# A change to a kernel

A Trainium2 kernel in raw Bass for eight cores. Each change is traced through the code before it is run; then its result is given, and at the end why.

## The inputs

From the reference program:

~~~python
kernel_name = 'mk_seq_postln_d4_jaxref_r8_7d17a3'
~~~

The reference program's inputs, by name, type and shape, before any split over the cores:

~~~text
L0_attn_x: float32 [16, 256, 128]
L0_attn_Wq: float32 [128, 128]
L0_attn_bq: float32 [128]
L0_attn_Wdown: float32 [128, 32]
L0_attn_bdown: float32 [32]
L0_attn_Wup: float32 [32, 256]
L0_attn_bup: float32 [256]
L0_attn_Wout: float32 [128, 128]
L0_attn_bout: float32 [128]
L0_ffn_wg1: float32 [128, 32]
L0_ffn_bg1: float32 [32]
L0_ffn_wg2: float32 [32, 8]
L0_ffn_w_in: float32 [8, 128, 256]
L0_ffn_w_out: float32 [8, 256, 128]
L1_attn_w_down_q: float32 [64, 128]
L1_attn_w_down_kv: float32 [64, 128]
L1_attn_w_up_q: float32 [1024, 64]
L1_attn_w_up_k: float32 [1024, 64]
L1_attn_w_up_v: float32 [1024, 64]
L1_attn_w_out: float32 [128, 1024]
L1_attn_ln_scale: float32 [128]
L1_attn_ln_bias: float32 [128]
L1_ffn_g_shared: float32 [128]
L1_ffn_W1_s: float32 [2, 128, 512]
L1_ffn_b1_s: float32 [2, 512]
L1_ffn_W2_s: float32 [2, 512, 128]
L1_ffn_b2_s: float32 [2, 128]
L1_ffn_g_routed: float32 [128]
L1_ffn_W1_r: float32 [8, 128, 512]
L1_ffn_b1_r: float32 [8, 512]
L1_ffn_W2_r: float32 [8, 512, 128]
L1_ffn_b2_r: float32 [8, 128]
L1_ffn_centroids: float32 [128, 8]
L2_attn_in_proj_w: float32 [512, 128]
L2_attn_conv_w: float32 [256, 4]
L2_attn_conv_b: float32 [256]
L2_attn_x_proj_w: float32 [40, 256]
L2_attn_dt_proj_w: float32 [256, 8]
L2_attn_dt_proj_b: float32 [256]
L2_attn_A_log: float32 [256, 16]
L2_attn_D: float32 [256]
L2_attn_out_proj_w: float32 [128, 256]
L2_ffn_shared_w1: float32 [512, 128]
L2_ffn_shared_w2: float32 [128, 512]
L2_ffn_experts_w1: float32 [8, 512, 128]
L2_ffn_experts_w2: float32 [8, 128, 512]
L2_ffn_gate_w: float32 [8, 128]
L3_attn_Wq: float32 [128, 128]
L3_attn_bq: float32 [128]
L3_attn_Wk: float32 [128, 128]
L3_attn_bk: float32 [128]
L3_attn_Wv: float32 [128, 128]
L3_attn_bv: float32 [128]
L3_attn_Wo: float32 [128, 128]
L3_attn_bo: float32 [128]
L3_ffn_w_gate: float32 [352, 128]
L3_ffn_w_up: float32 [352, 128]
L3_ffn_w_down: float32 [128, 352]
~~~

## The kernel

This version passes the check below. Parts that the changes do not touch are left out, as marked.

~~~python
from collections import namedtuple
from contextlib import ExitStack
import concourse.bass as bass
from concourse import mybir
F32, F32R, BF16 = mybir.dt.float32, mybir.dt.float32r, mybir.dt.bfloat16
ALU = mybir.AluOpType
ACT = mybir.ActivationFunctionType
AX = mybir.AxisListType
P = 128
NCORES = 8
SEQS, T, D = 16, 256, 128
S = SEQS // NCORES
NTOK = S * T
KC = T // P
NTILE = NTOK // P
# ... lines 16 to 21 left out
class Room(ExitStack):
# ... lines 23 to 25 left out
    def __call__(self, name, shape, dt=F32):
        return self.enter_context(self.nc.sbuf_tensor(f"{self.tag}_{name}", shape, dt, side=self.side))
class Chain:
    def __init__(self, eng, sem):
        self.eng, self.sem, self.k = eng, sem, 0
    def __call__(self, ins):
        self.k += 1
        ins.then_inc(self.sem, 1)
# ... lines 34 to 38 left out
class Tail:
# ... lines 40 to 42 left out
        self.cols = slice(s * T, (s + 1) * T)
        def sem(name):
            return prog.semaphore(f"{room.tag}_{name}{s}")
# ... lines 46 to 70 left out
    def act(self, act):
        act.wait_ge(self.xt_ps, 1)
        act.activation(self.prog.XH[:, self.cols], self.turn_ps, ACT.Copy).then_inc(self.xh_kept, 1)
# ... lines 74 to 120 left out
class Program:
    def __init__(self, nc, ins, out):
        self.nc, self.ins, self.out = nc, ins, out
        self.group_sems = []
    def build(self):
        nc = self.nc
        with ExitStack() as c:
# ... lines 128 to 130 left out
            self.idF = c.enter_context(nc.sbuf_tensor("idF", [P, P], F32))
            self.id2 = c.enter_context(nc.sbuf_tensor("id2", [P, P], F32))
            self.mhalf = c.enter_context(nc.sbuf_tensor("mhalf", [P, 8], F32))
            self.still = c.enter_context(nc.sbuf_tensor("still", [P, T], BF16))
# ... lines 135 to 202 left out
    def norm_stats(self, link, y, st, mv, ve, n, eps):
        v = self.nc.vector
        for t in range(n):
            ins = v.bn_stats(st[:, t, :], y[:, t, :])
# ... lines 207 to 209 left out
        for t in range(n):
            ins = v.bn_aggr(mv[:, t, :], st[:, t, :])
# ... lines 212 to 214 left out
    def load_x(self, first):
# ... lines 216 to 220 left out
        def sync(sp):
            sp.dma_start(xt_in, I["xt"]).then_inc(xt_loaded, 16)
            first.sync(sp)
            sp.dma_start(self.idF[:], I["ident"]).then_inc(self.ident_loaded, 16)
# ... lines 225 to 231 left out
        def scalar(act):
            first.scalar(act, 0)
            act.wait_ge(xt_loaded, 16)
            act.activation(self.XH[:], xt_in, ACT.Copy).then_inc(self.x_high, 1)
# ... lines 236 to 242 left out
    def head_attention(self, sb):
        nc, I, ps = self.nc, self.ins, self.ps
        H, DH, DL = 16, 8, 32
        SCALE = 1.0 / float(DH) ** 0.5
        def sem(name):
            return self.semaphore("a0_" + name)
# ... lines 249 to 267 left out
        def setup_scalar(act, part):
            if part == 0:
                act.dma_start(w_in[:], I["a0_w"]).then_inc(w_loaded, 16)
            else:
                act.wait_ge(up_loaded, 16)
                act.activation(uh[:], up_in[:], ACT.Copy).then_inc(up_high, 1)
# ... lines 274 to 283 left out
        def main(load):
# ... lines 285 to 292 left out
            bA, bB, bC, bD = ([ps[4 * s + n] for s in range(S)] for n in range(4))
# ... lines 294 to 318 left out
            def gpsimd(pool, ahead):
                load.gpsimd(pool)
                for s in range(S):
                    for k in range(2):
                        pool.wait_ge(products[s], k + 1)
                        pool.tensor_tensor(qkv[s][:, k, :], rope_t[s][:, 2 * k, :], rope_t[s][:, 2 * k + 1, :],
                                           ALU.add).then_inc(qk_done[s], 1)
# ... lines 326 to 334 left out
            def scalar(act, ahead):
                load.scalar(act)
                act.wait_ge(tables_loaded, TABLES)
                for s in range(S):
                    act.wait_ge(lat_ps[s], 1)
                    act.activation(lat_h[s][:], bB[s][0:DL, 0:T], ACT.Identity, bias=vec[0:DL, 2:3]).then_inc(lat_half[s], 1)
                for s in range(S):
                    for t in range(KC):
# ... lines 343 to 346 left out
                        act.activation(key_view(n), tok[n][:, D:2 * D].rearrange("p (g d) -> p g d", g=H),
                                       ACT.Copy).then_inc(tok_kept, 1)
                for s in range(S):
                    act.wait_ge(v_ps[s], 1)
                    act.activation(qkv[s][:, 2, :], bB[s][:, T:2 * T], ACT.Identity, bias=vec[:, 5:6]).then_inc(v_done[s], 1)
                ahead(act, slice(0, 1))
                for n in SHIFTED:
                    act.wait_ge(shifted, at(SHIFTED, n))
                    act.activation(pe_[:, n, :, :], s_[:, n, :, :], ACT.Exp, scale=SCALE).then_inc(exp_done, 1)
                    if n == SHIFTED[-2]:
                        ahead(act, slice(1, None))
                for s in range(S):
                    act.wait_ge(ont_ps[s], 1)
                    act.activation(ot[s][:], bB[s][:, 0:T], ACT.Copy).then_inc(ont_kept[s], 1)
                for s in range(S):
                    tail[s].act(act)
            def tensor(pe, ahead):
# ... lines 364 to 369 left out
                def latents():
# ... lines 371 to 379 left out
                    for s in range(S):
                        nc.tensor.matmul(bB[s][0:DL, 0:T], down_h, x_parts(s)[1], start=False, stop=True).then_inc(lat_ps[s], 1)
# ... lines 382 to 384 left out
                def raised(s, r, out):
                    cols = slice(r * D, (r + 1) * D)
                    return mm3(nc, out, uh[:, cols], ul[:, cols], lat_h[s][:], lat_l[s][:])
                def keys(s):
                    pe.wait_ge(lat_split[s], 1)
                    raised(s, 0, bC[s][:, 0:T])
                    raised(s, 1, bC[s][:, T:2 * T]).then_inc(k_ps[s], 1)
# ... lines 392 to 447 left out
                for s in range(S):
                    raised(s, 2, bB[s][:, T:2 * T]).then_inc(v_ps[s], 1)
# ... lines 450 to 464 left out
            def vector(dve, ahead):
# ... lines 466 to 470 left out
                for s in range(S):
                    dve.wait_ge(lat_half[s], 1)
                    v.scalar_tensor_tensor(lat_l[s][:], bB[s][0:DL, 0:T], vec[0:DL, 2:3], lat_h[s][:].bitcast(F32),
                                           ALU.add, ALU.subtract).then_inc(lat_split[s], 1)
                def rope(s, k):
# ... lines 476 to 479 left out
                    v.scalar_tensor_tensor(rope_t[s][:, 2 * k + 1, :], bank[s][:, T:2 * T], vec[:, 3 * k + 1:3 * k + 2],
                                           sin, ALU.add, ALU.mult).then_inc(products[s], 1)
# ... lines 482 to 507 left out
                def pv_products(n):
                    dve.wait_ge(exp_done, at(SHIFTED, n))
                    v.tensor_reduce(den[:, n, :], pe_[:, n, :, :], AX.X, ALU.add).then_inc(dchain, 1)
# ... lines 511 to 517 left out
                    else:
# ... lines 519 to 521 left out
                        v.tensor_reduce(out_view(n), prod[:, n, :].rearrange("p (h d g) -> p h d g", h=H, d=DH), AX.X,
                                        ALU.add).then_inc(dchain, 1)
# ... lines 524 to 561 left out
    def mixture(self, sb, router, act_fn, n_shared, ht, rms=False, biases=False, turned=True,
                high_by="scalar"):
        nc, I, ps, tag = self.nc, self.ins, self.ps, sb.tag
        NR = 8
# ... lines 566 to 568 left out
        NB = NTOK
# ... lines 570 to 576 left out
        GK = 32
# ... lines 578 to 580 left out
        def sem(name):
            return self.semaphore(f"{tag}_{name}")
        wr_in, wrh, wrl = sb("wr_in", [P, R]), sb("wrh", [P, R], F32R), sb("wrl", [P, R], F32R)
        rank = sb("rank", [P, NR])
        sel = sb("sel", [2 * GK, NR * P], F32R)
# ... lines 586 to 608 left out
        def setup_scalar(act):
            for e in range(EARLY):
                act.wait_ge(first_loaded[e], 16)
                act.activation(w_h[:, e, :], w_in[:, e, :], ACT.Copy).then_inc(first_high, 1)
# ... lines 613 to 615 left out
            act.activation(wrh[:], wr_in[:], ACT.Copy).then_inc(wr_high, 1)
# ... lines 617 to 622 left out
        def setup_gpsimd(pool):
            pool.dma_start(sel[:], I[f"{tag}_sel"]).then_inc(sel_loaded, 16)
# ... lines 625 to 638 left out
        def main():
# ... lines 640 to 646 left out
            if rms:
                st, mv, ve, rs, xn = (sb("st", [P, NTILE, 6]), sb("mv", [P, NTILE, 2]), sb("ve", [P, NTILE]),
                                      sb("rs", [P, NTILE]), sb("xn", [P, NTILE, D]))
                RH, RL = sb("RH", [P, 2, NB], F32R), sb("RL", [P, 2, NB], F32R)
# ... lines 651 to 688 left out
            def gpsimd(pool, ahead):
# ... lines 690 to 693 left out
                if rms:
                    pool.wait_ge(sse, 1)
                    pool.tensor_tensor(rs[:], ve[:], self.mhalf[:, 0:NTILE], ALU.pow).then_inc(rrs, 1)
                for e in range(NE):
# ... lines 698 to 700 left out
                    if acc_count(r) > 1 and 0 <= r < NR - 1:
                        pool.wait_ge(o_read, r + 1)
                        pool.wait_ge(acc_done, acc_count(r) - 1)
                        pool.tensor_tensor(acc[:], acc[:], tmp[:, r % 2, :], ALU.add).then_inc(acc_done, 1)
# ... lines 705 to 709 left out
            def scalar(act, ahead):
                def split(e):
# ... lines 712 to 715 left out
                    act.activation(w_h[:, e % WR, :], w_in[:, e % RAW, :], ACT.Copy).then_inc(w_high, 1)
# ... lines 717 to 719 left out
                def score():
                    act.wait_ge(shifted, 1)
                    act.activation(te[:], ta[:], ACT.Sigmoid if router == "sigmoid" else ACT.Exp).then_inc(exp_done, 1)
                if router != "mlp":
                    score()
                if rms:
                    act.wait_ge(rnt_ps, 1)
                    for g in range(2):
                        act.activation(RH[:, g, :], ps[bG][:], ACT.Copy, scale=gains[:, g:g + 1]).then_inc(rh_done, 1)
                for k in range(NU):
# ... lines 730 to 737 left out
                    if rounded_by_scalar(k):
# ... lines 739 to 741 left out
                        act.activation(hh[:, k % HR, :], hidden, ACT.Copy).then_inc(h_high_act, 1)
                    if k == GT:
                        act.wait_ge(gt_ps, 1)
                        act.activation(gst[:], ps[bR][0:2 * GK, :], ACT.Copy).then_inc(gt_high, 1)
                    for r in range(NR):
                        if gate_at(r) == k:
# ... lines 748 to 750 left out
                            act.activation(gsb[:, r % GB, :], ps[bG][:], ACT.Copy).then_inc(gbc_kept, 1)
# ... lines 752 to 754 left out
                    if n_shared and k == n_shared * ht + LAG - 1:
# ... lines 756 to 759 left out
                        act.activation(acc[:], ps[bO[0]][:], ACT.Copy).then_inc(acc_done, 1)
# ... lines 761 to 763 left out
            def tensor(pe, ahead):
# ... lines 765 to 795 left out
                def gate(r):
# ... lines 797 to 802 left out
                    nc.tensor.matmul(ps[bG][:], sel[:, r * P:(r + 1) * P], gst[:], start=True, stop=True).then_inc(gbc_ps, 1)
# ... lines 804 to 853 left out
                def turn_out(s, src, stop):
                    for t in range(KC):
                        cols = slice(s * T + t * P, s * T + (t + 1) * P)
# ... lines 857 to 869 left out
            def vector(dve, ahead):
# ... lines 871 to 916 left out
                def gated(r):
# ... lines 918 to 923 left out
                    if r == NR - 1:
                        for s in range(S):
                            cols = slice(s * T, (s + 1) * T)
                            v.tensor_tensor(out[:, cols], src[:, cols], gsb[:, r % GB, cols], ALU.mult).then_inc(last_gated, 1)
# ... lines 928 to 940 left out
                if rms:
                    link(self.norm_stats(link, self.X, st, mv, ve[:], NTILE, 1.1920929e-07))
                    link(v.tensor_tensor(st[:, :, 0], mv[:, :, 0], mv[:, :, 0], ALU.mult))
                    v.tensor_tensor(ve[:], ve[:], st[:, :, 0], ALU.add).then_inc(sse, 1)
# ... lines 945 to 994 left out
    def latent_attention(self, sb):
        nc, I, ps = self.nc, self.ins, self.ps
# ... lines 997 to 1011 left out
        def sem(name):
            return self.semaphore("a1_" + name)
# ... lines 1014 to 1017 left out
        sel_in, sel = sb("sel_in", [P, 2 * P]), sb("sel", [P, 2 * P], F32R)
# ... lines 1019 to 1027 left out
        def setup_scalar(act):
            for n in range(NUP):
                act.wait_ge(up_loaded[n], 16)
                act.activation(UH[:, n, :], up_in[:, n, :], ACT.Copy).then_inc(up_high, 1)
            act.wait_ge(loaded, 80)
            act.activation(wdh[:], wd_in[:], ACT.Copy).then_inc(wd_high, 1)
# ... lines 1034 to 1047 left out
        def main():
# ... lines 1049 to 1051 left out
            RT, NP = 4, 6
# ... lines 1053 to 1108 left out
            def gpsimd(pool, ahead):
                pool.wait_ge(ve_done, 1)
                pool.tensor_tensor(rs[:], ve[:], self.mhalf[:, 0:NTILE], ALU.pow).then_inc(rs_done, 1)
                for c in range(STEPS):
                    for r in range(2) if c < NG else ():
                        m = 2 * c + r
                        pool.wait_ge(rt_done, m + 1)
                        if m >= RT:
                            pool.wait_ge((qlow_done, klow_done)[r], (m - RT) // 2 + 1)
                            if r:
                                pool.wait_ge(hi_done, m - RT + 1)
                        pool.tensor_tensor(qk[:, m % RT, :], rt[:, m % RT, 0:T], rt[:, m % RT, T:2 * T], ALU.add).then_inc(add_done, 1)
# ... lines 1121 to 1137 left out
            def scalar(act, ahead):
                for i in range(S):
                    act.wait_ge(hf_done, i + 1)
                    act.activation(hh[:, i * T:(i + 1) * T], hf[:, i * T:(i + 1) * T], ACT.Copy).then_inc(hh_done, 1)
                for i in range(S):
                    act.wait_ge(c_ps, i + 1)
                    act.activation(C[:, :, i * T:(i + 1) * T], ps[bLAT[i]][:].rearrange("p (r t) -> p r t", r=2),
                                   ACT.Copy).then_inc(ch_done, 1)
                def exp(n):
# ... lines 1147 to 1149 left out
                    act.activation(pt[:, n % NP, :], ps[bST[n % 2]][:], ACT.Exp, scale=SCALE).then_inc(exp_done, 1)
                def high(g, r):
# ... lines 1152 to 1155 left out
                    act.activation((QH, KH)[r][:, g % RQK, :], qk[:, m % RT, :], ACT.Copy).then_inc(hi_done, 1)
                def turned(w):
# ... lines 1158 to 1162 left out
                    act.activation(ot[:, j:j + 2, :], ps[bOT[w]][:].rearrange("p (j t) -> p j t", j=2),
                                   ACT.Copy).then_inc(ot_kept, 1)
                for c in range(STEPS):
# ... lines 1166 to 1174 left out
                    if batch_at(c) is not None:
# ... lines 1176 to 1179 left out
                        act.activation(nm[:, b % 2, :], ps[bM][:, 0:T], ACT.Copy).then_inc(nm_kept, 1)
                    for i, k, half in values_at(c):
                        act.wait_ge(v_ps, values_before(i, k, half) + 1)
                        if i:
                            act.wait_ge(pv_done, (half + 1) * H // 2)
                        bank = bMISC if i else bPV[k]
                        act.activation(va[:, k, half * 8:(half + 1) * 8, 0:DH], ps[bank][:].rearrange("p (h d) -> p h d", d=DH),
                                       ACT.Copy).then_inc(v_kept, 1)
# ... lines 1188 to 1202 left out
            def tensor(pe, ahead):
# ... lines 1204 to 1210 left out
                for i in range(S):
                    pe.wait_ge(hl_done, i + 1)
                    cols = slice(i * T, (i + 1) * T)
# ... lines 1214 to 1217 left out
                def project(g, r):
# ... lines 1219 to 1223 left out
                    cols, col = slice(i * T, (i + 1) * T), slice(j * P, (j + 1) * P)
                    for sw in range(2):
                        out = ps[bQK[r]][:, sw * T:(sw + 1) * T]
                        nc.tensor.matmul(out, UH[:, 2 * r + sw, col], C[:, r, cols], start=True, stop=False)
                        m = nc.tensor.matmul(out, UL[:, 2 * r + sw, col], C[:, r, cols], start=False, stop=True)
                    m.then_inc(qk_ps, 1)
                def values(i, k, half):
                    if i:
                        pe.wait_ge(v_kept, values_before(i, k, half))
                        pe.wait_ge(ot_kept, issued["turns"])
                    elif half:
# ... lines 1235 to 1239 left out
                    t, col = slice(i * T + k * P, i * T + (k + 1) * P), slice(half * 512, (half + 1) * 512)
# ... lines 1241 to 1255 left out
                def turn_maxima(b):
                    pe.wait_ge(max_done, HPB * (b + 1))
                    for t in range(KC):
                        m = nc.tensor.transpose(ps[bM][:, t * P:(t + 1) * P], negm[:, b % 2, t, :], self.idF[:])
                    m.then_inc(nm_ps, 1)
                def scores(g):
# ... lines 1262 to 1267 left out
                    for u, rows in enumerate(HEAD_ROWS):
                        nc.tensor.matmul(ps[bST[u]][:].rearrange("p (k t) -> p k t", k=KC), sel[rows, g % 2 * P:(g % 2 + 1) * P],
                                         nm[rows, b % 2, :].unsqueeze(1).broadcast_to([P // 2, KC, T]), start=True, stop=False)
                    for k in range(KC):
                        kt, cols = slice(k * P, (k + 1) * P), slice(k * T, (k + 1) * T)
                        for kk, qq in ((KH, QH), (KL, QH), (KH, QL)):
                            last = k == KC - 1 and qq is QL
                            for u, rows in enumerate(HEAD_ROWS):
                                m = nc.tensor.matmul(ps[bST[u]][:, cols], kk[rows, j, kt], qq[rows, j, :], start=False, stop=last)
# ... lines 1277 to 1291 left out
                def turn_heads(w):
# ... lines 1293 to 1296 left out
                    elif w == LAST_TURNS[0]:
# ... lines 1298 to 1303 left out
                    for e in range(2):
                        j = 2 * w % NJ + e
                        for t in range(KC):
                            m = nc.tensor.transpose(ps[bOT[w]][:, e * T + t * P:e * T + (t + 1) * P],
                                                    o[:, t, 2 * j:2 * j + 2, :].rearrange("p h d -> p (h d)"), self.idF[:])
# ... lines 1309 to 1323 left out
                for c in range(STEPS):
# ... lines 1325 to 1347 left out
                    for i, k, half in values_at(c):
                        values(i, k, half)
# ... lines 1350 to 1364 left out
            def vector(dve, ahead):
                v = nc.vector
                link = Chain(dve, chain)
                self.norm_stats(link, self.X, st, mv, ve[:], NTILE, LN_EPS).then_inc(ve_done, 1)
                dve.wait_ge(rs_done, 1)
                for t in range(NTILE):
# ... lines 1371 to 1373 left out
                for i in range(S):
                    cols = slice(i * T, (i + 1) * T)
                    v.tensor_scalar(hf[:, cols], ps[bPRE][:, cols], ln[:, 0:1], ln[:, 1:2], ALU.mult, ALU.add).then_inc(hf_done, 1)
                for i in range(S):
                    cols = slice(i * T, (i + 1) * T)
                    dve.wait_ge(hh_done, i + 1)
                    v.tensor_tensor(hl[:, cols], hf[:, cols], hh[:, cols].bitcast(F32), ALU.subtract).then_inc(hl_done, 1)
                for i in range(S):
                    cols = slice(i * T, (i + 1) * T)
                    dve.wait_ge(ch_done, i + 1)
                    for r, rows in enumerate(LO_ROWS):
                        m = v.tensor_tensor(C[rows, r, cols], ps[bLAT[i]][rows, r * T:(r + 1) * T],
                                            C[rows, r, cols].bitcast(F32), ALU.subtract)
                    m.then_inc(cl_done, 1)
                def product(g, r):
                    m = 2 * g + r
                    dve.wait_ge(qk_ps, m + 1)
                    if m >= RT:
                        dve.wait_ge(add_done, m - RT + 1)
                    v.tensor_tensor(rt[:, m % RT, :], ps[bQK[r]][:], cs[:], ALU.mult).then_inc(rt_done, 1)
                def q_low(g):
                    dve.wait_ge(hi_done, 2 * g + 1)
                    v.tensor_tensor(QL[:, g % RQK, :], qk[:, 2 * g % RT, :], QH[:, g % RQK, :].bitcast(F32),
# ... lines 1397 to 1403 left out
                def normalise(g):
                    i, j = divmod(g, NJ)
# ... lines 1406 to 1416 left out
                def quantise(n):
                    k, part = divmod(n, PIECES)
                    def scaled(ins):
                        ins.then_inc(fw_scale, 1)
# ... lines 1421 to 1462 left out
                tail[1].dve_stats(dve, link)
                tail[1].dve_norm(dve)
                tail[1].dve_low(dve)
            return Engines(sync, gpsimd, scalar, tensor, vector)
        return setup, main
    def selective_scan(self, sb):
        nc, I, ps = self.nc, self.ins, self.ps
# ... lines 1470 to 1476 stand in the diff
        w_in, wh, wl = sb("w_in", [P, 4 * P]), sb("wh", [P, 4 * P], F32R), sb("wl", [P, 4 * P], F32R)
        xp_w, dt_w, out_w = sb("xp_w", [P, NCH, P]), sb("dt_w", [P, NCH * P]), sb("out_w", [P, NCH, D])
        sel = sb("sel", [64, 2 * NST * P], F32R)
        cw, cvec, a_log, am = sb("cw", [P, NCH, KCONV]), sb("cvec", [P, NCH, 3]), sb("a_log", [P, NCH, NST]), sb("a", [P, NCH, NST])
        w_loaded, loaded, sel_loaded, w_high = (sem("weights_loaded"), sem("constants_loaded"), sem("selectors_loaded"),
                                                sem("weights_high"))
        loads = ((xp_w, "m2_xp"), (dt_w, "m2_dt"), (out_w, "m2_out"), (cw, "m2_cw"), (cvec, "m2_cvec"), (a_log, "m2_alog"))
# ... lines 1484 to 1487 left out
        def setup_scalar(act):
            act.wait_ge(w_loaded, 16)
            act.activation(wh[:], w_in[:], ACT.Copy).then_inc(w_high, 1)
        def selectors_gpsimd(pool):
            pool.dma_start(sel[:], I["m2_sel"]).then_inc(sel_loaded, 16)
# ... lines 1493 to 1496 left out
            pool.wait_ge(sel_loaded, 16)
        setup = (Engines(setup_sync, setup_gpsimd, setup_scalar, idle, idle),
                 Engines(idle, selectors_gpsimd, idle, idle, idle))
        def main():
            sz, xt, delta, dx, cv = (sb(n, [P, NCH, NB]) for n in ("sz", "xt", "delta", "dx", "cv"))
            bc, bc_hi, dbl = sb("bc", [64, NB], F32R), sb("bc_hi", [64, NB], F32R), sb("dbl", [P, NB])
# ... lines 1503 to 1511 stand in the diff
            dbl_ps, dt_kept, bc_kept, bc_low, dp_ps = (sem("bcdt_ready"), sem("dt_kept"), sem("bc_high"), sem("bc_low"),
                                                       sem("dt_ready"))
            ab_done, en_done, rl_done, lw_done, dx_done = (sem("abs_done"), sem("exp_done"), sem("relu_done"), sem("ln_done"),
                                                           sem("delta_ready"))
            b_ps, c_ps, c_kept = sem("b_broadcast"), sem("c_broadcast"), sem("c_kept")
# ... lines 1517 to 1522 stand in the diff
            def gpsimd(pool, ahead):
                ahead(pool)
                for q in range(NQ):
                    n = q // NCH
                    pool.wait_ge(h_done, q + 1)
                    pool.wait_ge(c_kept, n + 1)
                    if q >= RC:
                        pool.wait_ge(sum_done, q - RC + 1)
                    pool.tensor_tensor(hc[:, q % RC, :], h[:, q % RH, :], cs[:, n % 2, :], ALU.mult).then_inc(hc_done, 1)
                for s in range(S):
                    tail[s].pool(pool)
            def scalar(act, ahead):
                for k in range(NCH):
                    act.wait_ge(xz_ps, NCH + k + 1)
                    act.activation(sz[:, k, :], ps[bZ[k]][:], ACT.Silu).then_inc(sz_done, 1)
                for k in range(NCH):
                    act.wait_ge(conv_done, k + 1)
                    act.activation(xt[:, k, :], cv[:, k, :], ACT.Silu, bias=cvec[:, k, 0:1]).then_inc(xt_done, 1)
                act.wait_ge(dbl_ps, 1)
                act.activation(dbl[DT, :], ps[bDBL][DT, :], ACT.Copy).then_inc(dt_kept, 1)
# ... lines 1543 to 1548 stand in the diff
                    act.activation(ab[:, k, :], ps[bDP[k]][:], ACT.Abs, bias=cvec[:, k, 1:2]).then_inc(ab_done, 1)
                for k in range(NCH):
                    act.wait_ge(ab_done, k + 1)
                    act.activation(en[:, k, :], ab[:, k, :], ACT.Exp, scale=-1.0).then_inc(en_done, 1)
                for k in range(NCH):
                    act.activation(rl[:, k, :], ps[bDP[k]][:], ACT.Relu, bias=cvec[:, k, 1:2]).then_inc(rl_done, 1)
                for k in range(NCH):
                    act.wait_ge(en_done, k + 1)
# ... lines 1557 to 1575 stand in the diff
                for bank, k in ((bX[0], 0), (bX[1], 1), (bZ[0], 2), (bZ[1], 3)):
                    s = slice(k * P, (k + 1) * P)
                    mm3(nc, ps[bank][:], wh[:, s], wl[:, s], self.XH[:], self.XL[:]).then_inc(xz_ps, 1)
                ahead(pe)
                for k in range(NCH):
                    pe.wait_ge(xt_done, k + 1)
                    m = nc.tensor.matmul(ps[bDBL][:], xp_w[:, k, :], xt[:, k, :], start=(k == 0), stop=(k == NCH - 1))
                m.then_inc(dbl_ps, 1)
                pe.wait_ge(dt_kept, 1)
                for k in range(NCH):
# ... lines 1586 to 1597 stand in the diff
                                     stop=True).then_inc(c_ps, 1)
# ... lines 1599 to 1608 stand in the diff
                for s in range(S):
                    tail[s].pe_residual()
                for s in range(S):
                    pe.wait_ge(y_done, s + 1)
                    for t in range(KC):
                        for k in range(NCH):
                            m = nc.tensor.matmul(tail[s].out_ps[:, t * P:(t + 1) * P],
# ... lines 1616 to 1618 left out
                self.keep_running(ps[bB[0]], 12)
                for s in range(S):
                    tail[s].pe(pe)
                self.keep_running(ps[bB[0]], 8)
            def vector(dve, ahead):
                v = nc.vector
                link = Chain(dve, chain)
                for k in range(NCH):
# ... lines 1627 to 1629 left out
                    for back in range(1, KCONV):
                        w = cw[:, k, KCONV - 1 - back:KCONV - back]
                        m = v.scalar_tensor_tensor(dst[:, :, back:], src[:, :, 0:T - back], w, dst[:, :, back:], ALU.mult, ALU.add)
# ... lines 1633 to 1636 left out
                dve.wait_ge(bc_kept, 1)
                v.tensor_tensor(bc[32:64, :], ps[bDBL][32:64, :], bc_hi[32:64, :].bitcast(F32), ALU.subtract).then_inc(bc_low, 1)
                for k in range(NCH):
                    dve.wait_ge(en_done, k + 1)
                    v.tensor_scalar(one[:, k, :], en[:, k, :], 1.0, 1.0, ALU.add, ALU.subtract).then_inc(one_done, 1)
                for k in range(NCH):
                    dve.wait_ge(rl_done, k + 1)
                    v.tensor_tensor(rl[:, k, :], rl[:, k, :], en[:, k, :], ALU.add).then_inc(sp_step, 1)
# ... lines 1645 to 1648 left out
                for k in range(NCH):
                    dve.wait_ge(lw_done, k + 1)
                    dve.wait_ge(sp_step, NCH + k + 1)
                    v.tensor_tensor(delta[:, k, :], rl[:, k, :], lw[:, k, :], ALU.add).then_inc(delta_done, 1)
                for k in range(NCH):
                    dve.wait_ge(delta_done, k + 1)
                    v.tensor_tensor(dx[:, k, :], delta[:, k, :], xt[:, k, :], ALU.mult).then_inc(dx_done, 1)
                    if k == 0:
# ... lines 1657 to 1681 stand in the diff
                    for k in range(NCH):
                        m = v.scalar_tensor_tensor(y[:, k, cols], xt[:, k, cols], cvec[:, k, 2:3], ps[bY[k]][:, cols],
                                                   ALU.mult, ALU.add)
                    link(m)
                    v.tensor_tensor(y[:, :, cols], y[:, :, cols], sz[:, :, cols], ALU.mult).then_inc(y_done, 1)
                for s in range(S):
                    tail[s].dve_stats(dve, link)
# ... lines 1689 to 1694 left out
    def window_attention(self, sb):
        nc, I, ps = self.nc, self.ins, self.ps
# ... lines 1697 to 1700 left out
        def sem(name):
            return self.semaphore("a3_" + name)
# ... lines 1703 to 1716 left out
        def setup_scalar(act):
            act.wait_ge(w_loaded, 16)
            act.activation(wh[:], w_in[:], ACT.Copy).then_inc(w_high, 1)
# ... lines 1720 to 1726 left out
        def main():
# ... lines 1728 to 1731 left out
            bA, bB, bC, bD = [ps[0], ps[4]], [ps[1], ps[5]], [ps[2], ps[6]], [ps[3], ps[7]]
            tail = [Tail(self, sb, s, bB[s][:, T:2 * T], None) for s in range(S)]
# ... lines 1734 to 1756 left out
            def scalar(act, ahead):
# ... lines 1758 to 1761 left out
                for s in range(S):
                    act.wait_ge(v_ps[s], 1)
                    act.activation(vp[s][:, W - 1:], bB[s][:, 0:T], ACT.Identity, bias=vec[:, 2:3]).then_inc(v_kept[s], 1)
                ahead(act)
                for s in range(S):
                    act.wait_ge(shifted[s], 1)
                    act.activation(e[s][:], e[s][:], ACT.Exp, scale=SCALE).then_inc(exp_done[s], 1)
            def tensor(pe, ahead):
# ... lines 1770 to 1773 left out
                for s in range(S):
                    xh, xl = self.XH[:, s * T:(s + 1) * T], self.XL[:, s * T:(s + 1) * T]
                    mm3(nc, bB[s][:, 0:T], wh[:, 2 * D:], wl[:, 2 * D:], xh, xl).then_inc(v_ps[s], 1)
                for s in range(S):
                    pe.wait_ge(prod_done[s], 1)
                    nc.tensor.matmul(bC[s][:], heads[:], prod[s][:, 0:2, :].rearrange("p j t -> p (j t)"), start=True, stop=True)
# ... lines 1780 to 1783 left out
                for s in range(S):
                    pe.wait_ge(den_done[s], 1)
                    for t in range(KC):
                        mm = nc.tensor.matmul(bD[s][:, t * H:(t + 1) * H], den[s][:, t * P:(t + 1) * P], self.idF[:, 0:P:DH],
                                              start=True, stop=True)
                    mm.then_inc(dent_ps[s], 1)
                for s in range(S):
                    pe.wait_ge(rec_done[s], 1)
                    for t in range(KC):
                        mm = nc.tensor.matmul(bD[s][:, T + t * P:T + (t + 1) * P],
                                              recw[s][:, t, :, :].rearrange("p h d -> p (h d)"), self.idF[:],
# ... lines 1795 to 1799 left out
                for s in range(S):
                    pe.wait_ge(on_done[s], 1)
                    for t in range(KC):
                        mm = nc.tensor.matmul(bB[s][:, T + t * P:T + (t + 1) * P], on[s][:, t * P:(t + 1) * P], wo[:],
                                              start=False, stop=(t == KC - 1))
                    mm.then_inc(tail[s].y_ps, 1)
            def vector(dve, ahead):
# ... lines 1807 to 1812 left out
                for s in range(S):
                    dve.wait_ge(s_ps[s], 1)
                    v.memset(bC[s][:, T:T + 1], PAST)
                    link(v.memset(bA[s][:, 0:2], PAST))
                    link(v.tensor_reduce(m[s][:], bC[s][:].rearrange("p (j t) -> p t j", j=2), AX.X, ALU.max))
                    link(v.tensor_tensor(m[s][:], m[s][:], bA[s][:, 0:T], ALU.max))
                    v.tensor_tensor(e[s][:, 0:2, :], bC[s][:].rearrange("p (j t) -> p j t", j=2),
                                    m[s][:].unsqueeze(1).broadcast_to([P, 2, T]), ALU.subtract)
                    v.tensor_tensor(e[s][:, 2, :], bA[s][:, 0:T], m[s][:], ALU.subtract).then_inc(shifted[s], 1)
                for s in range(S):
                    dve.wait_ge(exp_done[s], 1)
                    v.tensor_reduce(den[s][:], e[s][:].rearrange("p j t -> p t j"), AX.X, ALU.add).then_inc(den_done[s], 1)
# ... lines 1825 to 1832 left out
                for s in range(S):
                    dve.wait_ge(pv0_done[s], 1)
                    dve.wait_ge(pv_done[s], 1)
                    v.tensor_reduce(o[s][:], pv[s][:].rearrange("p j t -> p t j"), AX.X, ALU.add).then_inc(o_done[s], 1)
# ... lines 1837 to 1847 left out
    def fp4_mlp(self, sb):
        nc, I, ps = self.nc, self.ins, self.ps
        NCH = WIDE // P
# ... lines 1851 to 1853 left out
        def sem(name):
            return self.semaphore("f3_" + name)
# ... lines 1856 to 1858 left out
        def turn_weights():
            turned, kept = sem("weightsT_ready"), sem("weightsT_kept")
            banks = ps[7], ps[3], ps[7]
            def scalar(act):
                for k, (dst, bank) in enumerate(zip((wg[:], wu[:], wd[:].rearrange("p c d -> p (c d)")), banks)):
                    act.wait_ge(turned, k + 1)
                    act.activation(dst, bank[:, 0:NIP], ACT.Copy).then_inc(kept, 1)
            def tensor(pe):
                for k, bank in enumerate(banks):
                    if bank in banks[:k]:
                        pe.wait_ge(kept, banks.index(bank) + 1)
                    for j in range(NCH):
                        m = nc.tensor.transpose(bank[:, j * P:(j + 1) * P],
                                                self.wq[:, (k * NCH + j) * P:(k * NCH + j + 1) * P], self.idF[:])
                    m.then_inc(turned, 1)
                pe.wait_ge(kept, 2)
            return Engines(idle, idle, scalar, tensor, idle)
        def main():
# ... lines 1877 to 1885 left out
            xqt_ps, xqt_kept, gu_ps, silu_done, h_done = (both(sem, "xqT_ready"), both(sem, "xqT_kept"), both(sem, "gate_up_ready"),
                                                         both(sem, "silu_done"), both(sem, "h_done"))
# ... lines 1888 to 1906 left out
            def scalar(act, ahead):
                for s in range(S):
                    fp4[s].act_sign(act, self.X[:, s * KC:(s + 1) * KC, :].rearrange("p c d -> p (c d)"), NX, sign_done[s])
                def input_turned(s):
                    act.wait_ge(xqt_ps[s], 1)
                    act.activation(xqt[s][:], bank[s][0][:, 0:T], ACT.Copy).then_inc(xqt_kept[s], 1)
# ... lines 1913 to 1915 left out
                input_turned(0)
                silu(0, 0)
                input_turned(1)
# ... lines 1919 to 1921 left out
                for s in range(S):
                    act.wait_ge(ss_done[s], 1)
                    act.wait_ge(h_done[s], 1)
                    fp4[s].act_sign(act, h[s][:], NH, sign_done[s])
                for s in range(S):
                    act.wait_ge(hqt_ps[s], 1)
                    act.activation(hqt[s][:, 0:2, :], bank[s][0][:].rearrange("p (c t) -> p c t", c=2), ACT.Copy)
                    act.activation(hqt[s][:, 2, :], bank[s][1][:, 0:T], ACT.Copy).then_inc(hqt_kept[s], 1)
            def tensor(pe, ahead):
# ... lines 1931 to 1948 left out
                for s in range(S):
                    pe.wait_ge(h_done[s], 1)
# ... lines 1951 to 1964 left out
            def vector(dve, ahead):
                v = nc.vector
                link = Chain(dve, chain)
                def scaled(s, n):
                    def done(ins):
                        ins.then_inc(scale_done[s], 1)
# ... lines 1971 to 1982 left out
                for s in range(S):
# ... lines 1984 to 1986 left out
                    m.then_inc(h_done[s], 1)
                for s in range(S):
                    dve.wait_ge(h_done[s], 1)
# ... lines 1990 to 2003 left out
def layout_weights(inp):
# ... lines 2005 to 2034 left out
    for tag, shared in (("f0", 0), ("f1", 2), ("f2", 1)):
        a[tag + "_rank"] = np.broadcast_to(np.arange(8, 0, -1).astype(np.float32), (P, 8))
        sel = np.zeros((2, 32, 8, P), np.float32)
# ... lines 2038 to 2064 left out
    sel = np.zeros((P, 2, P), np.float32)
# ... lines 2066 to 2076 left out
    sel = np.zeros((64, 32, P), np.float32)
    for n in range(32):
        sel[n, n] = sel[32 + n, n] = 1
# ... lines 2080 to 2093 left out
def kernel(**inputs):
# ... lines 2095 to 2101 left out
    ins = {k[3:]: nc.dram_tensor(k, v.shape, mybir.dt.from_np(v.dtype), kind="ExternalInput").ap()
# ... lines 2103 to 2107 left out
~~~

## The check

Each version is built for the chip and then run in the instruction-level simulator with its race detector on. The run must end, and the outputs must be finite and agree with the reference within bounds. A version can fail by a data race, a semaphore race, a deadlock, NaN or inf, wrong values, a read of memory that it has not written, or a refusal by the build. The simulator fills memory that was never written with NaN and refuses most reads of bytes that still belong to an earlier tile. The race detector takes semaphore waits and drains, with what follows from them, as order. Queue order serves between TensorE's matmuls and transposes, except in the row-tile case below; on another engine it does not order a compute instruction's write after an earlier compute instruction's read, whatever the distance. It also counts as data races, when nothing orders them, two engines on one PSUM bank and 32-partition quadrant, reads included; two matmuls from different row tiles of one tiling mode into one bank and quadrant; and two Pool instructions in which different Q7 cores both read or both write the same 16 partitions, the cores being counted from each operand's start partition. A wait on an engine's compute instruction covers its earlier compute instructions. Most reads of SBUF or PSUM bytes last written under another tensor's name are refused, padding included.

## Change 1, to the kernel above

~~~diff
--- before.py
+++ after.py
@@ -1470,7 +1470,8 @@
         NST, KCONV, NCH = 16, 4, 2
         NB = NTOK
         NQ = NST * NCH
-        RA, RD, RH, RC = 2, 3, 4, 3
+        RA, RD, RH, RC, RT = 2, 3, 4, 3, 2
+        BY_VECTOR = (0, 1, 4, 7, 10, 13)
         DT = slice(64, 96)
         def sem(name):
             return self.semaphore("m2_" + name)
@@ -1503,9 +1504,14 @@
             ab, en, rl, one, lw = (sb(n, [P, NCH, NB]) for n in ("abs", "en", "relu", "one", "log"))
             dbu, h, hc, cs = (sb(n, [P, k, NB]) for n, k in (("dbu", RD), ("h", RH), ("hc", RC), ("cs", 2)))
             y = sb("gated", [P, NCH, NB])
+            dxt, bt = sb("dx_turned", [P, NTILE, NCH * P]), sb("b_turned", [P, NTILE, NST])
+            turned = sb("input_turned", [P, RT, NTILE, NCH * P])
+            dAs = sb("decay", [P, RA, NB])
             bX, bZ, bDBL, bDP, bB, bC, bY = (4, 7), (5, 6), 0, (4, 7), (0, 1), (2, 3), (5, 6)
             tail = [Tail(self, sb, s, ps[bank][:, 0:T], ps[bank][:, T:2 * T]) for s, bank in zip(range(S), (7, 4))]
             dA = [ps[bank][:] for bank in bDP]
+            def decay(q):
+                return dA[q % RA] if q // NCH in BY_VECTOR else dAs[:, q % RA, :]
             def after_first(t):
                 return t.rearrange("p (s t) -> p s t", s=S)[:, :, 1:]
             xz_ps, sz_done, conv_done, xt_done = sem("xz_ready"), sem("z_silu"), sem("conv_done"), sem("x_silu")
@@ -1517,6 +1523,14 @@
             dA_done, dbu_done, h_done, hc_done, sum_done = (sem("decay_ready"), sem("input_ready"), sem("state_ready"),
                                                            sem("readout_ready"), sem("readout_summed"))
             one_done, sp_step, delta_done = sem("one_plus_exp"), sem("softplus_step"), sem("softplus_done")
+            bt_ps, bt_kept, dxt_ps, dxt_kept = sem("bT_ready"), sem("bT_kept"), sem("dxT_ready"), sem("dxT_kept")
+            turned_done, input_ps = sem("turned_input_ready"), sem("input_back")
+            def vector_steps(n):
+                return sum(m in BY_VECTOR for m in range(n))
+            def scalar_steps(n):
+                return n - vector_steps(n)
+            def bank_users(b, n):
+                return [m for m in range(n) if m not in BY_VECTOR or m % 2 == b]
             y_done, chain, a_exp, a_neg = sem("gated_ready"), sem("dve_chain"), sem("a_exp"), sem("a_negated")
             def sync(sp, ahead):
                 ahead(sp)
@@ -1543,6 +1557,8 @@
                 act.activation(bc[0:32, :], ps[bDBL][0:32, :], ACT.Copy)
                 act.activation(bc_hi[32:64, :], ps[bDBL][32:64, :], ACT.Copy).then_inc(bc_kept, 1)
                 act.activation(am[:, 0, :], a_log[:, 0, :], ACT.Exp)
+                act.wait_ge(bt_ps, 1)
+                act.activation(bt[:], ps[bC[1]][:, 0:NTILE * NST].rearrange("p (t n) -> p t n", t=NTILE), ACT.Copy).then_inc(bt_kept, 1)
                 ahead(act)
                 for k in range(NCH):
                     act.wait_ge(dp_ps, k + 1)
@@ -1557,19 +1573,36 @@
                     act.activation(lw[:, k, :], en[:, k, :], ACT.Ln, bias=1.0).then_inc(lw_done, 1)
                 act.activation(am[:, 1, :], a_log[:, 1, :], ACT.Exp).then_inc(a_exp, 1)
                 act.wait_ge(a_neg, 1)
+                def turned_inputs(n, tiles):
+                    m = scalar_steps(n)
+                    if m >= RT:
+                        act.wait_ge(input_ps, NCH * (m - RT + 1))
+                    for t in tiles:
+                        ins = act.activation(turned[:, m % RT, t, :], dxt[:, t, :], ACT.Copy, scale=bt[:, t, n:n + 1])
+                    if tiles[-1] == NTILE - 1:
+                        ins.then_inc(turned_done, 1)
                 for q in range(NQ):
                     n, k = divmod(q, NCH)
                     if q < NCH:
                         act.wait_ge(dx_done, k + 1)
                     if q >= RA:
                         act.wait_ge(h_done, q - RA + 1)
-                    act.activation(after_first(dA[q % RA]), after_first(delta[:, k, :]), ACT.Exp,
+                    act.activation(after_first(decay(q)), after_first(delta[:, k, :]), ACT.Exp,
                                    scale=am[:, k, n:n + 1]).then_inc(dA_done, 1)
                     if k == 0:
                         act.wait_ge(c_ps, n + 1)
                         if n >= 2:
                             act.wait_ge(hc_done, 2 * n - 2)
                         act.activation(cs[:, n % 2, :], ps[bC[n % 2]][:], ACT.Copy).then_inc(c_kept, 1)
+                    if q < NCH:
+                        act.wait_ge(dxt_ps, k + 1)
+                        act.activation(dxt[:, k * KC:(k + 1) * KC, :], ps[bY[k]][:].rearrange("p (t d) -> p t d", t=KC),
+                                       ACT.Copy).then_inc(dxt_kept, 1)
+                        if k == NCH - 1:
+                            act.wait_ge(dxt_kept, NCH)
+                            turned_inputs(2, range(NTILE))
+                    if n >= 1 and n + 2 < NST and n + 2 not in BY_VECTOR:
+                        turned_inputs(n + 2, range(k * KC, (k + 1) * KC))
                 for s in range(S):
                     tail[s].act(act)
             def tensor(pe, ahead):
@@ -1586,12 +1619,32 @@
                     nc.tensor.matmul(ps[bDP[k]][:], dt_w[DT, k * P:(k + 1) * P], dbl[DT, :], start=True,
                                      stop=True).then_inc(dp_ps, 1)
                 pe.wait_ge(bc_low, 1)
+                for t in range(NTILE):
+                    m = nc.tensor.matmul(ps[bC[1]][:, t * NST:(t + 1) * NST], bc[:, t * P:(t + 1) * P], sel[:, 0:NST * P:P],
+                                         start=True, stop=True)
+                m.then_inc(bt_ps, 1)
+                def bank_free(b, n):
+                    users = bank_users(b, n)
+                    if users and users[-1] in BY_VECTOR:
+                        pe.wait_ge(dbu_done, NCH * (vector_steps(users[-1]) + 1))
+                    elif users:
+                        pe.wait_ge(h_done, NCH * users[-1] + b + 1)
+                def turn_back(n, k):
+                    m = scalar_steps(n)
+                    if k == 0:
+                        pe.wait_ge(turned_done, m + 1)
+                    bank_free(k, n)
+                    for t in range(NTILE):
+                        ins = nc.tensor.transpose(ps[bB[k]][:, t * P:(t + 1) * P], turned[:, m % RT, t, k * P:(k + 1) * P], self.idF[:])
+                    ins.then_inc(input_ps, 1)
                 def broadcast(n):
-                    if n >= 2:
-                        pe.wait_ge(dbu_done, 2 * n - 2)
-                    elif n == 1:
-                        pe.wait_ge(bc_kept, 1)
-                    nc.tensor.matmul(ps[bB[n % 2]][:], sel[:, n * P:(n + 1) * P], bc[:], start=True, stop=True).then_inc(b_ps, 1)
+                    if n in BY_VECTOR:
+                        if n == 0:
+                            pe.wait_ge(bc_kept, 1)
+                        bank_free(n % 2, n)
+                        nc.tensor.matmul(ps[bB[n % 2]][:], sel[:, n * P:(n + 1) * P], bc[:], start=True, stop=True).then_inc(b_ps, 1)
+                    if n == 1:
+                        pe.wait_ge(bt_kept, 1)
                     if n >= 2:
                         pe.wait_ge(c_kept, n - 1)
                     nc.tensor.matmul(ps[bC[n % 2]][:], sel[:, (NST + n) * P:(NST + n + 1) * P], bc[:], start=True,
@@ -1599,10 +1652,21 @@
                 broadcast(0)
                 broadcast(1)
                 pe.wait_ge(sz_done, NCH)
+                for half in range(NCH):
+                    for k in range(NCH):
+                        pe.wait_ge(dx_done, k + 1)
+                        for t in range(KC):
+                            cols = slice((half * KC + t) * P, (half * KC + t + 1) * P)
+                            m = nc.tensor.transpose(ps[bY[half]][:, (t * NCH + k) * P:(t * NCH + k + 1) * P], dx[:, k, cols], self.idF[:])
+                    m.then_inc(dxt_ps, 1)
                 for q in range(NQ):
                     n, k = divmod(q, NCH)
                     if k == 0 and n + 2 < NST:
                         broadcast(n + 2)
+                    if n + 1 < NST and n + 1 not in BY_VECTOR:
+                        turn_back(n + 1, k)
+                    if q < NCH:
+                        pe.wait_ge(dxt_kept, k + 1)
                     pe.wait_ge(hc_done, q + 1)
                     nc.tensor.matmul(ps[bY[k]][:], self.idF[:], hc[:, q % RC, :], start=(n == 0),
                                      stop=(n == NST - 1)).then_inc(sum_done, 1)
@@ -1657,25 +1721,30 @@
                         dve.wait_ge(rl_done, NCH)
                         for bank in dA:
                             v.memset(bank[:, 0:NB:T], 0.0)
+                        v.memset(dAs[:, :, 0:NB:T], 0.0)
                         dve.wait_ge(a_exp, 1)
                         v.tensor_scalar(am[:], am[:], -1.0, None, ALU.mult).then_inc(a_neg, 1)
                 def inputs(q):
                     n, k = divmod(q, NCH)
                     if q < NCH:
                         dve.wait_ge(dx_done, k + 1)
-                    dve.wait_ge(b_ps, n + 1)
+                    dve.wait_ge(b_ps, vector_steps(n) + 1)
                     if q >= RD:
                         dve.wait_ge(h_done, q - RD + 1)
                     v.tensor_tensor(dbu[:, q % RD, :], dx[:, k, :], ps[bB[n % 2]][:], ALU.mult).then_inc(dbu_done, 1)
                 inputs(0)
                 for q in range(NQ):
-                    if q + 1 < NQ:
+                    n, k = divmod(q, NCH)
+                    if q + 1 < NQ and (q + 1) // NCH in BY_VECTOR:
                         inputs(q + 1)
-                    dve.wait_ge(dbu_done, q + 1)
+                    if n in BY_VECTOR:
+                        dve.wait_ge(dbu_done, NCH * vector_steps(n) + k + 1)
+                    else:
+                        dve.wait_ge(input_ps, NCH * scalar_steps(n) + k + 1)
                     dve.wait_ge(dA_done, q + 1)
                     if q >= RH:
                         dve.wait_ge(hc_done, q - RH + 1)
-                    v.tensor_tensor_scan(h[:, q % RH, :], dA[q % RA], dbu[:, q % RD, :], 0.0, ALU.mult, ALU.add).then_inc(h_done, 1)
+                    v.tensor_tensor_scan(h[:, q % RH, :], decay(q), dbu[:, q % RD, :] if n in BY_VECTOR else ps[bB[k]][:], 0.0, ALU.mult, ALU.add).then_inc(h_done, 1)
                 dve.wait_ge(sum_done, NQ)
                 for s in range(S):
                     cols = slice(s * T, (s + 1) * T)
~~~

### Trace

1. The diff in order.
   - Constants: RT = 2 and BY_VECTOR = (0, 1, 4, 7, 10, 13).
   - Buffers: `dxt`, `bt`, `turned` (two slots) and `dAs`; `decay(q)` selects PSUM banks 4/7 or SBUF.
   - Semaphores: bt_ps, bt_kept, dxt_ps, dxt_kept, turned_done, input_ps; helpers `vector_steps`, `scalar_steps`, `bank_users`.
   - ScalarE: copies B transposed out of bank 3; copies dx transposed out of banks 5 and 6; scales it into `turned`.
   - TensorE: bt matmuls; `bank_free`; `turn_back` into bB[k] (banks 0, 1); `broadcast` writes B only for vector steps; dx transposes into bY.
   - VectorE: a memset of `dAs`, `inputs` only for vector steps, and a scan that reads dbu or bB[k].

2. Sizes: NTILE = 4, NCH = 2, KC = 2, NB = 512, NQ = 32. Per partition the new tensors take 4096 (`dxt`) + 256 (`bt`) + 8192 (`turned`) + 4096 (`dAs`) bytes, about 16 KiB. The total of the room lies in omitted lines, so no space finding can be formed.

3. The bt matmul: does `sel[:, 0:NST * P:P]` choose the right rows? The host sets `sel[n, n] = sel[32 + n, n] = 1`, so column n adds bc rows n and 32+n, high and low parts of B_n. The output is [128, 16] per tile, 64 columns of bank 3. `pe.wait_ge(bc_low, 1)` precedes it, so all of bc is written. ScalarE waits bt_ps 1 and raises bt_kept; `broadcast(1)` waits bt_kept before the C matmul overwrites bank 3. This closes.

4. Turning dx: each half puts four 128-column blocks at (t*2+k)*128 into bY[half], so `dxt[:, half*2+t, k*128+...]` is token by channel. Were banks 5 and 6 free? They are bZ, and `pe.wait_ge(sz_done, NCH)` stands in front. Are they kept before the readout sum starts there? At q = 0 and 1 the PE waits `dxt_kept, k + 1` before the sum into bY[k]. Could ScalarE at q = 0 hang on dxt_ps 1? That needs dx_done 2 from VectorE, which needs a_exp and delta, all issued by ScalarE before its q loop. No cycle here.

5. Same-engine reads on ScalarE: `turned_inputs(2, ...)` reads `dxt` and `bt`, both written by ScalarE. `act.wait_ge(dxt_kept, NCH)` stands before it, and that wait also covers the earlier bt copy. Closed.

6. The `turned` slots: n = 2 has m = 0 (slot 0), n = 3 has m = 1 (slot 1), n = 5 has m = 2, slot 0 again, after input_ps >= 2, which is both turn_backs of step 2. turned_done rises only on the tile-3 call, once per scalar step. Last step, n = 15: m = 9, wait input_ps >= 16, steps up to m = 7. The counts agree.

7. The `dAs` memset: columns 0 and 256 of both slots are zeroed by VectorE before a_neg, ScalarE waits a_neg before writing the rest, and the scan waits dA_done. Every byte that the scan reads is written and ordered. The scan has at most one PSUM tensor: dA in PSUM with dbu in SBUF, or dAs in SBUF with bB in PSUM. That meets the Trainium skill's PSUM page, which allows a VectorE instruction at most one tensor input from PSUM.

8. VectorE counts: b_ps wants vector_steps(n)+1, matching one increment per vector broadcast. dbu_done: steps 0 and 1 give 1 to 4; step 4 wants 2*2+1 = 5 and 6. input_ps: step 2 wants 1 and 2; step 3 wants 2*1+1 = 3 and 4. Consistent.

9. TensorE loop, first trips. q = 0: `broadcast(2)` only does C; n+1 = 1 is a vector step, so no turn_back. q = 2 (n = 1): `broadcast(3)` does C only; `turn_back(2, 0)` waits turned_done 1 and `bank_free(0, 2)`, users [0], hence dbu_done 2. q = 3: `turn_back(2, 1)`, users [1], dbu_done 4, which VectorE reaches with inputs(3) in trip q = 2. Both proceed; input_ps is 2.

10. q = 4 (n = 2, k = 0). The order in the loop is
   `if k == 0 and n + 2 < NST: broadcast(n + 2)`
   and only after it
   `if n + 1 < NST and n + 1 not in BY_VECTOR: turn_back(n + 1, k)`.
   So `broadcast(4)` is issued before `turn_back(3, 0)`. Step 4 is in BY_VECTOR, so it calls `bank_free(0, 4)`. bank_users(0, 4) keeps 0 (even vector), drops 1, keeps 2 and 3 (scalar): [0, 2, 3]. The last user is 3, not a vector step, so the line is `pe.wait_ge(h_done, NCH * users[-1] + b + 1)` = h_done >= 2*3+0+1 = 7.

11. Can h_done reach 7 while the PE stands there? The seventh increment is the scan of q = 6 (n = 3, k = 0). Before it VectorE waits `input_ps, NCH * scalar_steps(n) + k + 1` = 2*1+0+1 = 3. Only `turn_back` raises input_ps. Two increments have happened, for step 2; the third belongs to `turn_back(3, 0)`, which sits behind `broadcast(4)` on the same TensorE queue. A sequencer stopped on a wait issues nothing behind it.

12. Does any other engine offer a way round? Scans of q = 4 and 5 need input_ps 1 and 2 and run, if their decay is ready, so h_done reaches 6 and stops. GpSimd and ScalarE increment neither h_done nor input_ps. The PE is waiting on h_done 7, VectorE on input_ps 3: a closed cycle of two, independent of timing.

13. Later trips have the same form: `broadcast(7)` at n = 5 would wait on step 6's scan before `turn_back(6, ...)`. They are never reached.

14. Weighing: layout, counts, slot reuse and PSUM hand-over in the places before q = 4 close on printed lines, with no race or bad read found there. The cycle of steps 10 and 11 is met on every schedule. The forecast is a deadlock, TensorE held in `broadcast(4)` and VectorE in front of the scan of q = 6.

Verdict before the run: it deadlocks (chance of passing: 3 in 100).

### Result

The version deadlocked.

~~~text
DeadlockException: Deadlock detected!
simulate(): machine quiescent with 10 timeline(s) still parked — deadlock:
  Core 0: PE waits for DVE, DVE waits for PE.
  Core 0: PE is stuck at I-4415 (Matmult, kernel.py:1645): m2_state_ready (Sem141) is 6 and must be >= 7. DVE I-4729 (TensorScalarPtr, kernel.py:1747) would add 1, but comes 1 instruction after I-4728, where DVE is stuck; 25 more instructions would add to it.
  Core 0: DVE is stuck at I-4728 (EventSemaphore, just before kernel.py:1747): m2_input_back (Sem152) is 2 and must be >= 3. PE I-4423 (Matmult, kernel.py:1638) would add 1, but comes 6 instructions after I-4415, where PE is stuck; 17 more instructions would add to it.
  Core 0: ACT is stuck at I-4215 (Activation, kernel.py:1590): m2_state_ready (Sem141) is 6 and must be >= 7. DVE I-4729 (TensorScalarPtr, kernel.py:1747) would add 1, but comes 1 instruction after I-4728, where DVE is stuck; 25 more instructions would add to it.
  Core 0: SP is stuck at I-4903 (EventSemaphore, just after kernel.py:607): barrier_Pool_Activation_PE_DVE_SP_release (Sem97) is 0 and must be >= 1. PL I-4906 (EventSemaphore, just before kernel.py:194) would add 4, but comes 57 instructions after I-4030, where PL is stuck; 7 more instructions would add to it.
  Core 0: PL is stuck at I-4030 (EventSemaphor
~~~

## Trying a fix

Steps 10 and 11 found it: PE needs m2_state_ready 7 in broadcast(4); DVE needs m2_input_back 3 from the turn_back(3, 0) behind it. A second cycle follows: steps 7 and 13 need bank 1 after a scan that stands behind their own inputs call; bank 0 frees earlier.

~~~diff
--- before.py
+++ after.py
@@ -1531,5 +1531,7 @@
                 return n - vector_steps(n)
             def bank_users(b, n):
-                return [m for m in range(n) if m not in BY_VECTOR or m % 2 == b]
+                return [m for m in range(n) if m not in BY_VECTOR or input_bank(m) == b]
+            def input_bank(n):
+                return n if n < NCH else 0
             y_done, chain, a_exp, a_neg = sem("gated_ready"), sem("dve_chain"), sem("a_exp"), sem("a_negated")
             def sync(sp, ahead):
@@ -1638,10 +1640,11 @@
                         ins = nc.tensor.transpose(ps[bB[k]][:, t * P:(t + 1) * P], turned[:, m % RT, t, k * P:(k + 1) * P], self.idF[:])
                     ins.then_inc(input_ps, 1)
-                def broadcast(n):
+                def broadcast_input(n):
                     if n in BY_VECTOR:
                         if n == 0:
                             pe.wait_ge(bc_kept, 1)
-                        bank_free(n % 2, n)
-                        nc.tensor.matmul(ps[bB[n % 2]][:], sel[:, n * P:(n + 1) * P], bc[:], start=True, stop=True).then_inc(b_ps, 1)
+                        bank_free(input_bank(n), n)
+                        nc.tensor.matmul(ps[bB[input_bank(n)]][:], sel[:, n * P:(n + 1) * P], bc[:], start=True, stop=True).then_inc(b_ps, 1)
+                def broadcast(n):
                     if n == 1:
                         pe.wait_ge(bt_kept, 1)
@@ -1650,6 +1653,7 @@
                     nc.tensor.matmul(ps[bC[n % 2]][:], sel[:, (NST + n) * P:(NST + n + 1) * P], bc[:], start=True,
                                      stop=True).then_inc(c_ps, 1)
-                broadcast(0)
-                broadcast(1)
+                for n in range(2):
+                    broadcast_input(n)
+                    broadcast(n)
                 pe.wait_ge(sz_done, NCH)
                 for half in range(NCH):
@@ -1666,4 +1670,6 @@
                     if n + 1 < NST and n + 1 not in BY_VECTOR:
                         turn_back(n + 1, k)
+                    if k == NCH - 1:
+                        broadcast_input(n + 2)
                     if q < NCH:
                         pe.wait_ge(dxt_kept, k + 1)
@@ -1732,5 +1738,5 @@
                     if q >= RD:
                         dve.wait_ge(h_done, q - RD + 1)
-                    v.tensor_tensor(dbu[:, q % RD, :], dx[:, k, :], ps[bB[n % 2]][:], ALU.mult).then_inc(dbu_done, 1)
+                    v.tensor_tensor(dbu[:, q % RD, :], dx[:, k, :], ps[bB[input_bank(n)]][:], ALU.mult).then_inc(dbu_done, 1)
                 inputs(0)
                 for q in range(NQ):
~~~

B of step 4 now follows turn_back(3, 1) and waits for h_done 7, which the scan of q = 6 can give before inputs(8) in trip 7. Steps 7, 10 and 13 repeat this with h_done 13, 19 and 25. The next turn_back waits for dbu_done 6, 8, 10 or 12. The C broadcasts keep their place. No space is added. Wrong values or a race that the deadlock hid remain the risk. Chance of passing: 85 in 100.

The patched version passed the check.

The run confirms the combined patch in the simulator (not run on a chip). It cures the fault: B is issued only after both turn-backs of the step before. The second cycle, at steps 7 and 13, was never run alone, so the need for `input_bank` rests on the code. Given up are one trip of B's lead and the alternation of banks after step 1. Moving `inputs(14)` and `inputs(26)` behind the preceding scans would be another mend for that cycle (not run).

## Why change 1 failed

TensorE issues in program order, and a wait holds everything behind it on its engine. Before the change a B broadcast from step 2 on waited only on `dbu_done`, for products of a B already broadcast two steps earlier, so nothing behind it was needed. Scalar steps made scans users of the banks, fed by `turn_back` on the same queue. The waits are real semaphore waits, so a chip would hang as well (not run).

The trace in hindsight. Steps 10 to 12 decided it. One side remark is false: step 4 says "a_exp and delta, all issued by ScalarE", but `delta` is written by VectorE's `v.tensor_tensor(delta[:, k, :], ...)`; ScalarE supplies only inputs of it such as `lw`. The conclusion of no cycle there stands, since the run passed that place. Step 13 gives no count for `broadcast(7)`: the users of bank 1 end in step 6, so it needs 2*6+1+1 = 14, the scan of q = 13. Its "same form" leaves out that `inputs(14)` stands before that scan, so reordering TensorE alone would not have freed it. Step 2 left the space total open in omitted lines; the build's success settles it.

To carry over. When a prefetch shares buffers with a new producer on the same queue, compute what its buffer-free wait needs and check that none of the instructions feeding that count stands behind it, at each step where the buffer's last user is of the new kind. Then check the same on the consumer's queue, for each buffer.
